# A change to a kernel

A Trainium2 kernel in Tile for eight cores. Each change is traced through the code before it is run; then its result is given, and at the end why.

## The inputs

From the reference program:

~~~python
kernel_name = 'mk_conv_seq_d2_conv_nchw256_r2_7018dc'
~~~

The reference program's inputs, by name, type and shape, before any split over the cores:

~~~text
x: bfloat16 [4, 128, 32, 32]
L0_conv_W_in1: bfloat16 [512, 128]
L0_conv_conv_w1: bfloat16 [256, 4]
L0_conv_conv_b1: bfloat16 [256]
L0_conv_W_x1: bfloat16 [40, 256]
L0_conv_W_dt1: bfloat16 [256, 8]
L0_conv_b_dt1: bfloat16 [256]
L0_conv_A_log1: bfloat16 [256, 16]
L0_conv_D_skip1: bfloat16 [256]
L0_conv_W_out1: bfloat16 [128, 256]
L0_conv_W_in2: bfloat16 [512, 128]
L0_conv_conv_w2: bfloat16 [256, 4]
L0_conv_conv_b2: bfloat16 [256]
L0_conv_W_x2: bfloat16 [40, 256]
L0_conv_W_dt2: bfloat16 [256, 8]
L0_conv_b_dt2: bfloat16 [256]
L0_conv_A_log2: bfloat16 [256, 16]
L0_conv_D_skip2: bfloat16 [256]
L0_conv_W_out2: bfloat16 [128, 256]
L1_conv_gamma0: bfloat16 [128]
L1_conv_beta0: bfloat16 [128]
L1_conv_w0: bfloat16 [128, 128, 3, 3]
L1_conv_gamma1: bfloat16 [128]
L1_conv_beta1: bfloat16 [128]
L1_conv_w1: bfloat16 [128, 128, 3, 3]
~~~

## The kernel

This version passes the check below. Parts that the changes do not touch are left out, as marked.

~~~python
import numpy as np
import ml_dtypes
import concourse.bass as bass
import concourse.tile as tile
from concourse import mybir
from concourse.masks import make_identity
from concourse.replica_groups import PhysicalAddress, get_dma_mask_from_physical, logical_to_physical_core_id
BF = mybir.dt.bfloat16
F32 = mybir.dt.float32
ACT = mybir.ActivationFunctionType
ALU = mybir.AluOpType
G8 = [list(range(8))]
CORES = ("core_a", "core_b", "hbm")
def input_shard_spec():
    return {"x": (None, CORES, None, None)}
def kernel(tc, ins, outs):
    nc = tc.nc
    out = outs[0]
    PSUM = bass.MemoryType.PSUM
    bfnp = ml_dtypes.bfloat16
    rows = np.arange(128)
    mx_np = np.zeros((128, 2, 16, 16), np.float32)
# ... lines 23 to 29 left out
    for lb in range(4):
# ... lines 31 to 41 left out
    with (
        tc.tile_pool(name="cst", bufs=1) as cst,
        tc.tile_pool(name="wk", bufs=1) as wk,
        tc.tile_pool(name="dr", bufs=1, space=bass.MemoryType.DRAM) as dr,
    ):
        pid_act = nc.scalar.partition_id()
        pid_dve = nc.vector.partition_id()
        ident = cst.tile([128, 128], BF, name="ident")
        make_identity(nc, ident[:])
        xtok = wk.tile([128, 4, 128], BF, name="xtok")
        win = [cst.tile([128, 4, 128], BF, name=f"win{m}") for m in range(2)]
        cw = [cst.tile([128, 2, 4], BF, name=f"cw{m}") for m in range(2)]
        cb = [cst.tile([128, 2], BF, name=f"cb{m}") for m in range(2)]
        wx = [cst.tile([40, 256], BF, name=f"wx{m}") for m in range(2)]
        wdt = [cst.tile([128, 2, 8], BF, name=f"wdt{m}") for m in range(2)]
        bdt = [cst.tile([128, 256], BF, name=f"bdt{m}") for m in range(2)]
        alog = [cst.tile([128, 2, 16], BF, name=f"alog{m}") for m in range(2)]
        dsk = [cst.tile([128, 2], BF, name=f"dsk{m}") for m in range(2)]
        wout = [cst.tile([128, 256], BF, name=f"wout{m}") for m in range(2)]
        cwt = [cst.tile([128, 1152], BF, name=f"cwt{i}") for i in range(2)]
        mx = cst.tile([128, 2, 256], BF, name="mx")
        cmk = cst.tile([128, 8], BF, name="cmk")
        gm = cst.tile([128, 2, 4, 16], F32, name="gm")
        hm = cst.tile([128, 2], F32, name="hm")
        gb = cst.tile([128, 4], BF, name="gb")
        def W(n, m):
            return ins[f"L0_conv_{n}{m + 1}"]
# ... lines 69 to 86 left out
        par = cst.tile([128, 2, 2, 2], F32, name="par")
        aexp = cst.tile([128, 2, 32], F32, name="aexp")
        arep = cst.tile([128, 2, 2, 8, 16], BF, name="arep")
        abc = cst.tile([128, 2, 256], BF, name="abc")
        cwf = cst.tile([128, 2, 8], F32, name="cwf")
        gbf = cst.tile([128, 4], F32, name="gbf")
        onesE = cst.tile([128, 128], F32, name="onesE")
        one1 = cst.tile([128, 128], BF, name="one1")
        xT = wk.tile([128, 560], BF, name="xT")
        xS = wk.tile([128, 4, 128], BF, name="xS")
        xP = wk.tile([128, 4, 2, 8, 8], BF, name="xP")
        xcY = wk.tile([128, 2, 2, 4, 2, 8, 8], BF, name="xcY")
        perm = cst.tile([128, 2, 8, 8], BF, name="perm")
        wcT = cst.tile([128, 2, 2, 4, 128], BF, name="wcT")
        wzT = cst.tile([128, 2, 2, 128], BF, name="wzT")
        wxT = cst.tile([128, 2, 2, 40], BF, name="wxT")
        wxC = cst.tile([128, 2, 2, 8, 16], BF, name="wxC")
        wdtT = cst.tile([8, 2, 2, 128], BF, name="wdtT")
        wdd = cst.tile([128, 2, 2, 2, 128], BF, name="wdd")
        woT = cst.tile([128, 2, 2, 128], BF, name="woT")
        diagD = cst.tile([128, 2, 2, 128], BF, name="diagD")
        diagC = wk.tile([128, 2, 2, 4, 128], BF, name="diagC")
        sgn = cst.tile([128, 2, 1152], BF, name="sgn")
        esum = cst.tile([128, 2], F32, name="esum")
        ejk = cst.tile([128, 128], F32, name="ejk")
        cT = cst.tile([128, 2, 9, 128], BF, name="cT")
        eb = cst.tile([128, 2], F32, name="eb")
        enE = cst.tile([128, 1], F32, name="enE")
        gam1 = cst.tile([128, 1], F32, name="gam1")
        xc = wk.tile([128, 2, 2, 512], BF, name="xc")
        zs = wk.tile([128, 2, 4, 256], BF, name="zs")
        dt = wk.tile([128, 2, 4, 256], BF, name="dt")
        uT = wk.tile([128, 2, 4, 256], BF, name="uT")
        bcT = wk.tile([128, 2, 4, 32], BF, name="bcT")
        bc2 = wk.tile([128, 2, 4, 16], F32, name="bc2")
        cbs = wk.tile([128, 2, 4], F32, name="cbs")
        dcb = wk.tile([128, 2, 4, 128], BF, name="dcb")
        zz = wk.tile([128, 520], BF, name="zz")
        idr = cst.tile([128, 128, 16], BF, name="idr")
        BM8 = [[wk.tile([128, 8, 256], BF, name=f"bm8{m}{i}") for i in range(2)] for m in range(2)]
        BD = [dr.tile([2, 128, 1040], BF, name=f"bd{m}") for m in range(2)]
        cm = wk.tile([128, 2, 8, 4, 2, 4, 8], BF, name="cm")
        xs = wk.tile([128, 4, 128], BF, name="xs")
        st = wk.tile([128, 4, 2], F32, name="st")
        sqj = wk.tile([128, 128], F32, name="sqj")
        big = wk.tile([128, 4736], BF, name="big")
        s128 = wk.tile([128, 3], F32, name="s128")
        sall = wk.tile([128, 9, 4], F32, name="sall")
        fall = [wk.tile([128, 8, 256], BF, name=f"fall{i}") for i in range(2)]
        xpad = wk.tile([128, 36, 34], BF, name="xpad")
        ypad = wk.tile([128, 18, 34], BF, name="ypad")
        hmx = cst.tile([128, 2, 2, 32], BF, name="hmx")
        sm = cst.tile([128, 12], F32, name="sm")
        ep0 = cst.tile([16, 3], F32, name="ep0")
        mhalf = cst.tile([128, 1], F32, name="mhalf")
        s16 = cst.tile([16, 3], F32, name="s16")
        bns = cst.tile([128, 2, 6], F32, name="bns")
        sv = cst.tile([128, 4], F32, name="sv")
        sg = cst.tile([128, 4], F32, name="sg")
        hx = cst.tile([128, 2, 2, 32], BF, name="hx")
        hy = cst.tile([128, 2, 32], BF, name="hy")
        res = wk.tile([128, 512], BF, name="res")
        fo = wk.tile([128, 2, 256], BF, name="fo")
        dm = wk.tile([128, 512], BF, name="dm")
        cmkf = cst.tile([128, 8], F32, name="cmkf")
        AE = [wk.tile([128, 4, 512], BF, name=f"ae{m}") for m in range(2)]
# ... lines 153 to 171 left out
        scp = tc.alloc_tile_pool(name="scp", bufs=1)
        AT = {}
        DD = {}
        MODE = ["P", "P"]
        def aload(m, lb, t0=0, t1=8):
            if (m, lb) not in AT:
                AT[m, lb] = scp.tile([128, 8, 512], BF, name=f"a{m}", tag=f"a{m}", bufs=3)
            a = AT[m, lb]
            nc.sync.dma_start(
                out=a[:, t0:t1, :].rearrange("p t f -> p (t f)"),
                in_=DD[m][lb, :, 2 * t0 : 2 * t1, :].rearrange("s a d -> s (a d)").unsqueeze(1).broadcast_to([8, 16, (t1 - t0) * 512]),
            )
        def amul(eng, m, lb, t0, t1):
            a = AT[m, lb][:, t0:t1, :].rearrange("p t (q d) -> p (t q) d", q=2)
            eng.tensor_tensor(a, a, abc[:, m, :].unsqueeze(1).broadcast_to([128, 2 * (t1 - t0), 256]), op=ALU.mult)
        def aexpo(m, lb, t0, t1):
            a = AT[m, lb][:, t0:t1, :]
            nc.scalar.activation(a, a, ACT.Exp)
        def bload(m, lb):
            bdv = BD[m][:]
            for j in range(2):
                nc.sync.dma_start(
                    out=BM8[m][lb % 2][64 * j : 64 * j + 64, 4 * j : 4 * j + 4, :].rearrange("p t f -> p (t f)"),
                    in_=bass.AP(tensor=bdv.tensor, offset=bdv.offset + ((lb % 2) * 128 + 64 * j) * 1040, ap=[[1024, 64], [1, 1024]]),
                )
        def bmake(m, lb):
            nc.vector.tensor_tensor(
                BM8[m][lb % 2][:].rearrange("p t (a n) -> p (t a) n", n=16),
                idr[:],
                bcT[:, m, lb, 0:16].unsqueeze(1).broadcast_to([128, 128, 16]),
                op=ALU.mult,
            )
        def bwrite(m, lb):
            bdv = BD[m][:]
            nc.sync.dma_start(
                out=bass.AP(tensor=bdv.tensor, offset=bdv.offset + (lb % 2) * 128 * 1040, ap=[[1040, 128], [1, 16]]),
                in_=bcT[:, m, lb, 0:16],
            )
        with tc.tile_pool(name="ps", bufs=1, space=PSUM) as ps, tc.tile_pool(name="sc", bufs=1) as sc:
            turn = {"x": 0, "t": 0}
            PT = {}
            def xtag():
                turn["x"] += 1
                return f"h{turn['x'] % 2}"
            def ttag():
                turn["t"] += 1
                return ("tr", "o")[turn["t"] % 2]
            def warm(n, tr=False):
                wu = ps.tile([128, 512], F32, name="wu", tag="tr" if tr else xtag(), bufs=1 if tr else 2)
                for _ in range(n):
                    nc.tensor.matmul(wu[:], dm[:, 0:128], dm[:], start=True, stop=True)
            def warm2(n):
                wu = ps.tile([128, 512], F32, name="wu", tag="y", bufs=2)
                for _ in range(n):
                    nc.tensor.matmul(wu[:], dm[:, 0:128], dm[:], start=True, stop=True)
            def px(m, k):
                p = ps.tile([128, 512], F32, name="px", tag=xtag(), bufs=2)
                for j in range(4):
                    nc.tensor.matmul(p[:], wcT[:, m, k, j, :], xT[:, j * 16 : j * 16 + 512], start=(j == 0), stop=(j == 3))
                nc.scalar.activation(xc[:, m, k, :], p[:], ACT.Silu, bias=par[:, m, 0, k : k + 1])
            def diagc(m):
                nc.vector.tensor_copy(cwf[:, m, :], cw[m][:].rearrange("p k j -> p (k j)"))
                for k in range(2):
                    for j in range(4):
                        if m == 0 and k == 1:
                            nc.scalar.activation(diagC[:, m, k, j, :], ident[:], ACT.Copy, scale=cwf[:, m, k * 4 + j : k * 4 + j + 1])
                        else:
                            nc.vector.tensor_scalar(diagC[:, m, k, j, :], ident[:], cwf[:, m, k * 4 + j : k * 4 + j + 1], None, op0=ALU.mult)
            def pw(m, k):
                p = ps.tile([128, 512], F32, name="pw", tag="y", bufs=2)
                nc.tensor.matmul(p[:], win[m][:, k, :], diagC[:, m, k, :, :].rearrange("p j c -> p (j c)"), start=True, stop=True)
                w = wcT[:, m, k, :, :].rearrange("p j c -> p (j c)")
                if m == 0:
                    nc.scalar.activation(w, p[:], ACT.Copy)
                else:
                    nc.vector.tensor_copy(w, p[:])
            def wdt_t(m):
                ptd = ps.tile([8, 2, 128], BF, name="ptd", tag=ttag(), bufs=1)
                for k in range(2):
                    nc.tensor.transpose(ptd[:, k, :], wdt[m][:, k, :], ident[:])
                nc.vector.tensor_copy(wdtT[:, m, :, :], ptd[:])
            def wx_t(m):
                ptx = ps.tile([128, 2, 40], BF, name="ptx", tag=ttag(), bufs=1)
                for k in range(2):
                    nc.tensor.transpose(ptx[:, k, :], wx[m][:, k:256:2], ident[0:40, 0:40])
                nc.vector.tensor_copy(wxT[:, m, :, :], ptx[:])
                nc.vector.tensor_copy(wxC[:, m, :, :, :], wxT[:, m, :, 24:40].unsqueeze(2).broadcast_to([128, 2, 8, 16]))
            def pdd(m):
                p = ps.tile([128, 512], F32, name="pdd", tag="y", bufs=2)
                for k in range(2):
                    nc.tensor.matmul(p[:, k * 256 : (k + 1) * 256], wx[m][0:8, k:256:2], wdtT[:, m, :, :].rearrange("r k d -> r (k d)"), start=True, stop=True)
                nc.vector.tensor_copy(wdd[:, m, :, :, :].rearrange("p a b d -> p (a b d)"), p[:])
            def a_rep(m):
                nc.gpsimd.tensor_scalar(
                    arep[:, m, :, :, :],
                    aexp[:, m, :].rearrange("p (k n) -> p k n", k=2).unsqueeze(2).broadcast_to([128, 2, 8, 16]),
                    -1.0,
                    None,
                    op0=ALU.mult,
                )
            def a_t(m):
                pta = ps.tile([128, 2, 128], BF, name="pta", tag=ttag(), bufs=1)
                for k in range(2):
                    nc.tensor.transpose(pta[:, k, :], arep[:, m, k, :, :].rearrange("p s n -> p (s n)"), ident[:])
                nc.vector.tensor_copy(abc[:, m, :], pta[:].rearrange("p k d -> p (k d)"))
            def wz_t(m):
                ptz = ps.tile([128, 2, 128], BF, name="ptz", tag=ttag(), bufs=1)
                for k in range(2):
                    nc.tensor.transpose(ptz[:, k, :], win[m][:, 2 + k, :], ident[:])
                nc.vector.tensor_copy(wzT[:, m, :, :], ptz[:])
            def pz(m, h):
                p = ps.tile([128, 2, 256], F32, name="pz", tag=xtag(), bufs=2)
                for i in range(2):
                    lb = 2 * h + i
                    nc.tensor.matmul(p[:, i, :], xP[:, lb, :, :, :].rearrange("c q t s -> c (q t s)"), wzT[:, m, :, :].rearrange("p k d -> p (k d)"), start=(i == 0), stop=(i == 1), skip_group_check=True)
                nc.scalar.activation(zs[:, m, 2 * h : 2 * h + 2, :], p[:], ACT.Silu)
            def xproj(m):
                pb = ps.tile([128, 4, 32], F32, name="pb", tag="y", bufs=2)
                for lb in range(4):
                    for k in range(2):
                        nc.tensor.matmul(pb[:, lb, :], xc[:, m, k, lb * 128 : (lb + 1) * 128], wxT[:, m, k, 8:40], start=(k == 0), stop=(k == 1))
                nc.vector.tensor_copy(bcT[:, m, :, :], pb[:])
            def cmask_pe(m):
                pr = ps.tile([128, 512], F32, name="pr", tag=ttag(), bufs=1)
                PT["c", m] = pr
                for k in range(2):
                    nc.tensor.matmul(pr[:], wxC[:, m, k, :, :].rearrange("p s n -> p (s n)"), xc[:, m, k, :], start=(k == 0), stop=(k == 1))
            def cmask(m):
                prv = PT["c", m][:].rearrange("p (l b e q s) -> p b l e q s", b=4, e=2, q=2, s=8)
                for tp in range(4):
                    nc.vector.tensor_tensor(
                        cm[:, m, :, tp, :, tp, :].rearrange("p (l e) q s -> p l e q s", e=2),
                        prv[:, tp, :, :, :, :],
                        cmk[:].unsqueeze(1).unsqueeze(1).unsqueeze(1).broadcast_to([128, 4, 2, 2, 8]),
                        op=ALU.mult,
                    )
            def cmask_act(m):
                cv = cm[:]
                for s_ in range(8):
                    nc.scalar.activation(
                        bass.AP(tensor=cv.tensor, offset=cv.offset + 2048 * m + s_, ap=[list(cv.ap[0]), [512, 4], [72, 4], [256, 2], [32, 2]]),
                        PT["c", m][:, s_::8].rearrange("p (l b e q) -> p l b e q", l=4, b=4, e=2),
                        ACT.Copy,
                        scale=cmkf[:, s_ : s_ + 1],
                    )
            def xcy(m):
                for k in range(2):
                    for q in range(2):
                        nc.gpsimd.tensor_copy(
                            xcY[:, m, k, :, q, :, :].rearrange("c a (e b) s -> c a e b s", e=2),
                            xc[:, m, k, :].rearrange("c (a b e q s) -> c a e b q s", a=4, b=4, e=2, q=2)[:, :, :, :, q, :],
                        )
            def pdt(m, h):
                p = ps.tile([128, 2, 256], F32, name="pdt", tag=xtag(), bufs=2)
# ... lines 326 to 345 left out
            def dwrite(m, lb):
                nc.sync.dma_start(out=DD[m][lb, :, :, :].rearrange("s a d -> a s d"), in_=dt[:, m, lb, :])
            def umul_pe(m, h):
                ptc = ps.tile([128, 2, 2, 128], BF, name="ptc", tag=ttag(), bufs=1)
                PT[m, h] = ptc
                for i in range(2):
                    for k in range(2):
                        lb = 2 * h + i
                        nc.tensor.transpose(ptc[:, i, k, :], xc[:, m, k, lb * 128 : (lb + 1) * 128], ident[:])
            def umul(m, h):
                nc.vector.tensor_tensor(
                    uT[:, m, 2 * h : 2 * h + 2, :],
                    dt[:, m, 2 * h : 2 * h + 2, :],
                    PT[m, h][:].rearrange("p a k d -> p a (k d)"),
                    op=ALU.mult,
                )
            def wo_pe(m):
                pto = ps.tile([128, 2, 128], BF, name="pto", tag=ttag(), bufs=1)
                PT["wo", m] = pto
                for k in range(2):
                    nc.tensor.transpose(pto[:, k, :], wout[m][:, k:256:2], ident[:])
            def wo_act(m):
                nc.scalar.activation(woT[:, m, :, :], PT["wo", m][:], ACT.Copy)
            def early(m, t):
                early_pe(m, t)
                early_dve(m, t)
            def early_pe(m, t):
                pfd = ps.tile([128, 2, 256], F32, name="pfd", tag="y", bufs=2)
                j = t // 2
                for q in range(2):
                    nc.tensor.matmul(
# ... lines 377 to 380 left out
                        stop=(q == 1),
                        skip_group_check=True,
                    )
                PT["e", m, t] = pfd
            def early_dve(m, t):
                pfd = PT["e", m, t]
                nc.vector.tensor_tensor(
                    AE[m][:, t, :].rearrange("p (q d) -> p q d", q=2),
                    pfd[:],
                    abc[:, m, :].unsqueeze(1).broadcast_to([128, 2, 256]),
                    op=ALU.mult,
                )
            def eexp(m, t):
                nc.scalar.activation(AE[m][:, t, :], AE[m][:, t, :], ACT.Exp)
            def dcbs(lb):
                for m in range(2):
                    if MODE[m] == "P":
                        nc.vector.tensor_scalar(dcb[:, m, lb, :], perm[:].rearrange("p q t s -> p (q t s)"), cbs[:, m, lb : lb + 1], None, op0=ALU.mult)
            for m in range(2):
                DD[m] = dr.tile([4, 8, 16, 256], BF, name=f"dd{m}")
# ... lines 401 to 404 left out
            pxt = ps.tile([128, 4, 128], BF, name="pxt", tag=ttag(), bufs=1)
            for b in range(4):
                nc.tensor.transpose(pxt[:, b, :], xtok[:, b, :], ident[:])
            nc.vector.tensor_copy(
                xT[:, 48:560].rearrange("c (l g b) -> c b g l", g=4, b=4),
# ... lines 410 to 422 left out
            for m in range(2):
                nc.gpsimd.tensor_copy(par[:, m, 1, :], dsk[m][:])
                for k in range(2):
                    nc.gpsimd.tensor_scalar(diagD[:, m, k, :], ident[:], par[:, m, 1, k : k + 1], None, op0=ALU.mult)
            big_ready = [nc.gpsimd.memset(big[:, 0:64], 0.0), nc.gpsimd.memset(big[:, 4160:4736], 0.0)]
            cc_open = tc.collective(replica_groups=G8, shared_outs=[big[:], s128[:], sall[:], fall[0][:], fall[1][:]], sems=7)
            cc = cc_open.__enter__()
            nc.gpsimd.tensor_copy(perm[:].rearrange("p q (e b) s -> p b e q s", e=2), ident[:].rearrange("p (b e q s) -> p b e q s", b=4, e=2, q=2))
            nc.gpsimd.tensor_copy(cmkf[:], cmk[:])
            pw(0, 0)
            wz_t(0)
            wz_t(1)
            pw(0, 1)
            nc.scalar.activation(ejk[:, 0:1], dm[:, 0:1], ACT.Silu)
            diagc(1)
            px(0, 0)
# ... lines 439 to 461 left out
            for m in range(2):
                if MODE[m] == "P":
                    nc.vector.tensor_tensor(bc2[:, m, :, :], bcT[:, m, :, 0:16], bcT[:, m, :, 16:32], op=ALU.mult)
                    nc.vector.tensor_reduce(cbs[:, m, :], bc2[:, m, :, :], axis=mybir.AxisListType.X, op=ALU.add)
            bmake(0, 0)
            bmake(1, 0)
# ... lines 468 to 478 left out
            cmask_pe(0)
            nc.scalar.activation(ejk[:, 0:1], dm[:, 0:1], ACT.Exp)
            xcy(0)
            xcy(1)
# ... lines 483 to 496 left out
                bload(m, 1)
            H = {}
            Y = {}
            BT = {}
            def bmat(m, l, h, last):
                lb, t = l // 8, l % 8
                for q in range(2):
                    nc.tensor.matmul(
                        h[:, q * 256 : (q + 1) * 256],
                        BM8[m][lb % 2][:, t, q * 128 : (q + 1) * 128],
                        uT[:, m, lb, :],
                        start=(q == 0),
                        stop=(last and q == 1),
                        skip_group_check=True,
                    )
            def bstep(m, l):
                if l > 31 or (MODE[m] == "P" and l > 30):
                    return
                h = ps.tile([128, 512], F32, name=f"h{m}", tag=f"h{m}", bufs=2)
                if MODE[m] == "P":
                    H[m, l] = h[:]
                    bmat(m, l, h, l == 0)
                else:
                    bmat(m, l, h, True)
                    bt = sc.tile([128, 512], BF, name=f"b{m}", tag=f"b{m}", bufs=8)
                    H[m, l] = bt[:]
                    nc.scalar.activation(bt[:], h[:], ACT.Copy)
            def av(m, l):
                lb, t = l // 8, l % 8
                return AE[m][:, t, :] if l < 4 else AT[m, lb][:, t, :]
            def mstep(m, l):
                a = av(m, l)
                nc.vector.tensor_tensor(a, a, H[m, l - 1], op=ALU.mult)
                if l < 31 and MODE[m] == "P":
                    nc.tensor.matmul(H[m, l], ident[:], a, start=False, stop=True, skip_group_check=True)
            def hstep(m, l):
                if MODE[m] == "S":
                    nc.vector.tensor_tensor(H[m, l], av(m, l), H[m, l], op=ALU.add)
            def ypair(m, l):
                lb, b = l // 8, (l % 8) // 2
                for e in range(2):
# ... lines 538 to 540 left out
                    for q in range(2):
                        g = 2 * q + e
                        nc.tensor.matmul(
                            Y[lb][32 * g : 32 * g + 32, m, :],
                            cm[:, m, 2 * lb + e, b, q, :, :].rearrange("p a s -> p (a s)"),
                            a[:, q * 256 : (q + 1) * 256],
                            start=False,
                            stop=(b == 3 and e == 1 and q == 1),
                            skip_group_check=True,
                            tile_position=(0, 32 * g),
                        )
            def yinit(lb):
                y = ps.tile([128, 2, 256], F32, name="y", tag="y", bufs=2)
                Y[lb] = y
                for m in range(2):
                    for k in range(2):
                        nc.tensor.matmul(y[:, m, k * 128 : (k + 1) * 128], xcY[:, m, k, lb, :, :, :].rearrange("d q t s -> d (q t s)"), diagD[:, m, k, :], start=(m == 0 and k == 0), stop=False, skip_group_check=True)
                    if MODE[m] == "P":
                        nc.tensor.matmul(y[:, m, :], dcb[:, m, lb, :], uT[:, m, lb, :], start=False, stop=False, skip_group_check=True)
            YGS = {}
            def op_gate(lb):
                yg = sc.tile([128, 4, 128], BF, name="yg", tag="yg", bufs=2)
                YGS[lb] = yg
                nc.vector.tensor_tensor(yg[:].rearrange("p (m k) d -> p m (k d)", m=2), Y[lb][:], zs[:, :, lb, :], op=ALU.mult)
            def op_trans(lb):
                pyt = ps.tile([128, 4, 128], BF, name="pyt", tag="tr", bufs=1)
                for i in range(4):
                    nc.tensor.transpose(pyt[:, i, :], YGS[lb][:, i, :], ident[:])
                PT["y", lb] = pyt
            def op_ygt(lb):
                pyt = PT["y", lb]
                ygT = sc.tile([128, 4, 128], BF, name="ygT", tag="ygT", bufs=2)
                nc.scalar.activation(
                    ygT[:].rearrange("p i (q s b e) -> p (i q) e b s", q=2, b=4, e=2),
                    pyt[:].rearrange("p i (q e b s) -> p (i q) e b s", q=2, b=4, e=2),
                    ACT.Copy,
                )
                YGS[lb] = ygT
            def op_out(lb):
                po = ps.tile([128, 128], F32, name="po", tag="o", bufs=1)
                nc.tensor.matmul(po[:], xS[:, lb, :], ident[:], start=True, stop=False)
                for i in range(4):
                    nc.tensor.matmul(po[:], YGS[lb][:, i, :], woT[:, i // 2, i % 2, :], start=False, stop=(i == 3))
                PT["o", lb] = po
            def op_send(lb):
                po = PT["o", lb]
                nc.scalar.activation(xs[:, lb, :], po[:], ACT.Copy, accum_out=st[:, lb, 0:1])
                incs.append(
                    cc.remote_dma_broadcast_einops(
                        big[lb::4, 64:4160].rearrange("p (b t f) -> p b t f", b=4, t=8),
                        xs[:, lb, :],
                        remote_sem=cc.sems[0],
                        repeat="R (g b t) f -> S (R g) b t f",
                        sizes={"b": 4, "t": 8},
                    )
                )
                nc.scalar.activation(sqj[:], po[:], ACT.Square, accum_out=st[:, lb, 1:2])
            def unit(U):
                r = U % 8
                return r % 2, 1 + U // 8, (r // 2) * 2, (r // 2) * 2 + 2
            def cv_sgn(i):
                nc.scalar.activation(sgn[:, i, :], cwt[i][:], ACT.Sign)
            def cv_trans(i, g):
                sv_ = sgn[:, i, :].rearrange("o (i a) -> o a i", a=9)
                pcw = ps.tile([128, 3, 128], BF, name="pcw", tag=f"h{g % 2}" if i == 0 else ("h1", "tr", "h1")[g], bufs=1 if i and g == 1 else 2)
                for j in range(3):
                    nc.tensor.transpose(pcw[:, j, :], sv_[:, g * 3 + j, :], ident[:])
                if g == 1:
                    nc.vector.tensor_copy(cT[:, i, g * 3 : g * 3 + 3, :], pcw[:])
                else:
                    nc.scalar.activation(cT[:, i, g * 3 : g * 3 + 3, :], pcw[:], ACT.Copy)
            PEE = {}
            def cv_mean_pe(i):
                sv_ = sgn[:, i, :].rearrange("o (i a) -> o a i", a=9)
                wv_ = cwt[i][:].rearrange("o (i a) -> o a i", a=9)
                pee = ps.tile([128, 128], F32, name="pee", tag=("o", "tr")[i], bufs=1)
                PEE[i] = pee
                for j in range(9):
                    nc.tensor.matmul(pee[:], sv_[:, j, :], wv_[:, j, :], start=(j == 0), stop=(j == 8))
            def cv_mean(i):
                nc.vector.scalar_tensor_tensor(ejk[:], PEE[i][:], 1.0, ident[:], op0=ALU.mult, op1=ALU.mult, accum_out=esum[:, i : i + 1])
            def cv_fin_pe():
                PEE[2] = ps.tile([128, 2], F32, name="pe", tag="o", bufs=1)
                nc.tensor.matmul(PEE[2][:], onesE[:], esum[:], start=True, stop=True)
            def cv_fin():
                nc.vector.tensor_copy(eb[:], PEE[2][:])
                nc.vector.tensor_scalar(enE[:], eb[:, 0:1], eb[:, 0:1], 1.0e-30, op0=ALU.mult, op1=ALU.max)
                nc.vector.reciprocal(enE[:], enE[:])
                nc.vector.tensor_scalar(sall[:, 8, 2:3], enE[:], 8.0e-5, None, op0=ALU.mult)
            dve_x = {l: [] for l in range(40)}
            pe_x = {l: [] for l in range(40)}
            act_x = {l: [] for l in range(40)}
            pool_x = {l: [] for l in range(40)}
            sp_x = {l: [] for l in range(40)}
            for t in (4, 6):
                pool_x[0].append(lambda t=t: amul(nc.gpsimd, 0, 0, t, t + 2))
                if t == 4:
                    dve_x[1].append(lambda t=t: amul(nc.vector, 1, 0, t, t + 2))
                else:
                    pool_x[0].append(lambda t=t: amul(nc.gpsimd, 1, 0, t, t + 2))
                for m in range(2):
                    act_x[t - 2].append(lambda m=m, t=t: aexpo(m, 0, t, t + 2))
            act_x[9].append(
                lambda: nc.scalar.activation(
                    xS[:].rearrange("c a (s t) -> c a t s", t=8),
                    xT[:, 48:560].rearrange("c (a t s) -> c a t s", a=4, t=8),
                    ACT.Copy,
                )
            )
            DVU = {2: 7, 4: 9, 6: 11, 8: 13, 14: 19, 20: 23, 22: 27}
            for U in range(24):
                u = unit(U)
                if U in DVU:
                    dve_x[DVU[U]].append(lambda u=u: amul(nc.vector, *u))
                    act_x[DVU[U] + 1].append(lambda u=u: aexpo(*u))
                else:
                    pool_x[max(U - 1, 0)].append(lambda u=u: amul(nc.gpsimd, *u))
                    act_x[U + 5].append(lambda u=u: aexpo(*u))
            for lb in range(3):
                l0 = 8 * lb + 8
                dve_x[l0].append(lambda lb=lb: op_gate(lb))
                pe_x[l0 + 3].append(lambda lb=lb: op_trans(lb))
                act_x[l0 + 4].append(lambda lb=lb: op_ygt(lb))
                pe_x[l0 + 5].append(lambda lb=lb: op_out(lb))
                act_x[l0 + 6].append(lambda lb=lb: op_send(lb))
                pe_x[l0].append(lambda lb=lb: yinit(lb + 1))
            for m in range(2):
                for h in range(2):
                    sp_x[1 + h].append(lambda m=m, h=h: aload(m, 2, 4 * h, 4 * h + 4))
# ... lines 670 to 674 left out
                sp_x[17].append(lambda m=m: nc.sync.dma_start(out=cwt[m][:], in_=ins[f"L1_conv_w{m}"][:, :, :, :].rearrange("o i a b -> o (i a b)")))
            for i in range(2):
                act_x[25 + 3 * i].append(lambda i=i: cv_sgn(i))
            pool_x[30].append(lambda: [nc.gpsimd.memset(fall[0][:], 0.0), nc.gpsimd.memset(fall[1][:], 0.0)])
            pool_x[24].append(lambda: [nc.gpsimd.memset(xpad[:], 0.0), nc.gpsimd.memset(ypad[:], 0.0)])
            def small_prep():
                nc.gpsimd.tensor_copy(gbf[:], gb[:])
                nc.gpsimd.memset(ep0[:], 0.0)
                nc.gpsimd.memset(ep0[:, 1:2], 1e-5)
                nc.gpsimd.memset(mhalf[:], -0.5)
                nc.gpsimd.memset(sall[:, 8, :], 0.0)
                nc.gpsimd.tensor_scalar(gam1[:], gbf[:, 2:3], 8.0**0.5, None, op0=ALU.mult)
                nc.gpsimd.tensor_copy(hmx[:].rearrange("p a b w -> p a (b w)"), hm[:].unsqueeze(2).broadcast_to([128, 2, 64]))
            def hm_load():
                pid_pool = nc.gpsimd.partition_id()
                nc.gpsimd.dma_start(out=hm[:], in_=hm_d[bass.ds(pid_pool, 1), :, :].rearrange("a p f -> (a p) f"))
            pool_x[23].append(hm_load)
            pool_x[25].append(small_prep)
            for m in range(2):
                pe_x[1 + 3 * m].append(lambda m=m: umul_pe(m, 1))
                dve_x[3 + 2 * m].append(lambda m=m: umul(m, 1))
                pe_x[7].append(lambda m=m: wo_pe(m))
                act_x[8 + m].append(lambda m=m: wo_act(m))
            for lb in range(1, 4):
                dve_x[8 * lb - 5].insert(0, lambda lb=lb: dcbs(lb))
            pe_x[2].append(lambda: yinit(0))
            pe_x[1].append(lambda: warm2(4))
            def run(q, l):
                for f in q[l]:
                    f()
            incs = []
            if True:
# ... lines 707 to 717 left out
                cmask_pe(1)
                run(pool_x, 0)
                for l in range(1, 32):
                    mstep(0, l)
# ... lines 722 to 730 left out
                    bstep(1, l + 1)
                    run(act_x, l)
                    run(dve_x, l)
                    if l >= 30:
                        for m in range(2):
                            ypair(m, 2 * l - 32)
                    elif l % 4 == 3:
                        for m in range(2):
                            ypair(m, l - 3)
                            ypair(m, l - 1)
                    run(pe_x, l)
                    run(pool_x, l)
                    run(sp_x, l)
                yg = sc.tile([128, 4, 128], BF, name="yg", tag="yg", bufs=2)
                ygT = sc.tile([128, 4, 128], BF, name="ygT", tag="ygT", bufs=2)
                for m in (1, 0):
                    nc.vector.tensor_tensor(yg[:, 2 * m : 2 * m + 2, :].rearrange("p k d -> p (k d)"), Y[3][:, m, :], zs[:, m, 3, :], op=ALU.mult)
                for m in (1, 0):
                    pyt = ps.tile([128, 2, 128], BF, name="pyt", tag="tr" if m else "o", bufs=1)
                    for k in range(2):
                        nc.tensor.transpose(pyt[:, k, :], yg[:, 2 * m + k, :], ident[:])
                    o_ = ygT[:, 2 * m : 2 * m + 2, :].rearrange("p i (q s b e) -> p (i q) e b s", q=2, b=4, e=2)
                    i_ = pyt[:].rearrange("p i (q e b s) -> p (i q) e b s", q=2, b=4, e=2)
                    if m:
                        nc.scalar.activation(o_, i_, ACT.Copy)
                    else:
                        nc.vector.tensor_copy(o_, i_)
                YGS[3] = ygT
                op_out(3)
                op_send(3)
                pst = ps.tile([16, 3], F32, name="pst", tag="y", bufs=2)
                for lb in range(3):
                    nc.tensor.matmul(pst[:, 0:2], gm[:, 0, lb, :], st[:, lb, :], start=(lb == 0), stop=False, skip_group_check=True)
                    nc.tensor.matmul(pst[:, 2:3], gm[:, 1, lb, :], st[:, lb, 0:1], start=False, stop=False, skip_group_check=True)
                cv_trans(0, 0)
                cv_trans(0, 1)
                nc.tensor.matmul(pst[:, 0:2], gm[:, 0, 3, :], st[:, 3, :], start=False, stop=False, skip_group_check=True)
                nc.tensor.matmul(pst[:, 2:3], gm[:, 1, 3, :], st[:, 3, 0:1], start=False, stop=True, skip_group_check=True)
                nc.vector.tensor_tensor(s16[:], pst[:], ep0[:], op=ALU.add)
                inc1 = cc.remote_dma_broadcast_einops(s128[:], s16[:], remote_sem=cc.sems[1], repeat="R p f -> S (R p) f")
                cc.wait_inc(cc.sems[0], sum(incs), acquire=[big[:]])
                cc.wait_inc(cc.sems[1], inc1, acquire=[s128[:]])
                cv_trans(0, 2)
                cv_mean_pe(0)
                cv_mean_pe(1)
                warm2(4)
                nc.vector.scalar_tensor_tensor(sm[:, 0:1], s128[:, 2:3], s128[:, 0:1], s128[:, 1:2], op0=ALU.mult, op1=ALU.add)
                nc.gpsimd.tensor_tensor(sm[:, 1:2], sm[:, 0:1], mhalf[:], op=ALU.pow)
                nc.vector.tensor_tensor(sm[:, 2:3], s128[:, 2:3], gbf[:, 0:1], op=ALU.mult)
                nc.vector.tensor_tensor(sm[:, 3:4], sm[:, 1:2], gbf[:, 0:1], op=ALU.mult)
                nc.vector.scalar_tensor_tensor(sm[:, 4:5], sm[:, 2:3], sm[:, 1:2], gbf[:, 1:2], op0=ALU.mult, op1=ALU.add)
                sc0, bi0 = sm[:, 3:4], sm[:, 4:5]
                for r0, r1 in ((2, 13), (13, 18)):
                    nc.scalar.activation(
                        xpad[:, r0:r1, 1:33],
                        big[:, bass.ds(pid_act * 512 + 32 * r0, 32 * (r1 - r0))].rearrange("p (r w) -> p r w", w=32),
                        ACT.Relu,
                        bias=bi0,
                        scale=sc0,
                    )
                halo = big[:, bass.ds(pid_dve * 512, 1152)].rearrange("p (g r w) -> p g r w", g=2, w=32)[:, :, 0:2, :]
                nc.vector.tensor_scalar(hx[:], halo, sc0, bi0, op0=ALU.mult, op1=ALU.add)
                for g in range(2):
                    nc.vector.scalar_tensor_tensor(xpad[:, 18 * g : 18 * g + 2, 1:33], hx[:, g, :, :], 0.0, hmx[:, g, :, :], op0=ALU.max, op1=ALU.mult)
                nc.vector.tensor_copy(res[:], big[:, bass.ds(pid_dve * 512 + 64, 512)])
                cv_mean(0)
                cv_mean(1)
                pc1 = []
                for i, (r0, r1) in enumerate(((0, 10), (10, 16))):
                    p = ps.tile([128, r1 - r0, 32], F32, name="pc1", tag="h0", bufs=2)
                    pc1.append(p)
                    for j in range(9):
                        dy, dx = j // 3, j % 3
                        nc.tensor.matmul(p[:], cT[:, 0, j, :], xpad[:, r0 + 1 + dy : r1 + 1 + dy, dx : dx + 32], start=(j == 0), stop=(j == 8))
                    nc.vector.bn_stats(bns[:, i, :], p[:].rearrange("p r w -> p (r w)"))
                cv_fin_pe()
                pch = ps.tile([128, 2, 32], F32, name="pch", tag="h1", bufs=2)
                for j in range(9):
                    dy, dx = j // 3, j % 3
                    nc.tensor.matmul(pch[:], cT[:, 0, j, :], xpad[:, dy : dy + 18 : 17, dx : dx + 32], start=(j == 0), stop=(j == 8))
                nc.vector.bn_aggr(sv[:, 0:2], bns[:])
                nc.vector.scalar_tensor_tensor(sv[:, 2:3], sv[:, 0:1], sv[:, 0:1], sv[:, 1:2], op0=ALU.mult, op1=ALU.add)
                nc.vector.tensor_scalar(sv[:, 3:4], sv[:, 0:1], -0.125, None, op0=ALU.mult)
                inc2 = cc.remote_dma_broadcast_einops(sall[:, 0:8, :], sv[:], remote_sem=cc.sems[2], repeat="R p f -> S p R f")
                cc.wait_inc(cc.sems[2], inc2, acquire=[sall[:]])
                cv_fin()
                for g in range(3):
                    cv_trans(1, g)
                warm2(8)
                nc.vector.tensor_reduce(sg[:], sall[:].rearrange("p r f -> p f r"), axis=mybir.AxisListType.X, op=ALU.add)
                nc.vector.scalar_tensor_tensor(sm[:, 6:7], sg[:, 0:1], sg[:, 3:4], sg[:, 2:3], op0=ALU.mult, op1=ALU.add)
                nc.gpsimd.tensor_tensor(sm[:, 7:8], sm[:, 6:7], mhalf[:], op=ALU.pow)
                nc.vector.tensor_tensor(sm[:, 8:9], sg[:, 3:4], gam1[:], op=ALU.mult)
                nc.vector.tensor_tensor(sm[:, 9:10], sm[:, 7:8], gam1[:], op=ALU.mult)
                nc.vector.scalar_tensor_tensor(sm[:, 10:11], sm[:, 8:9], sm[:, 7:8], gbf[:, 3:4], op0=ALU.mult, op1=ALU.add)
                sc1, bi1 = sm[:, 9:10], sm[:, 10:11]
                for i, (r0, r1) in enumerate(((1, 11), (11, 17))):
                    nc.scalar.activation(ypad[:, r0:r1, 1:33], pc1[i][:], ACT.Relu, bias=bi1, scale=sc1)
                nc.vector.tensor_scalar(hy[:], pch[:], sc1, bi1, op0=ALU.mult, op1=ALU.add)
                nc.vector.scalar_tensor_tensor(ypad[:, 0:18:17, 1:33], hy[:], 0.0, hmx[:, :, 0, :], op0=ALU.max, op1=ALU.mult)
                for h in range(2):
                    pc2 = ps.tile([128, 8, 32], F32, name="pc2", tag="h1", bufs=2)
                    for j in range(9):
                        dy, dx = j // 3, j % 3
                        nc.tensor.matmul(pc2[:], cT[:, 1, j, :], ypad[:, 8 * h + dy : 8 * h + dy + 8, dx : dx + 32], start=(j == 0), stop=(j == 8))
                    nc.vector.scalar_tensor_tensor(fo[:, h, :], pc2[:].rearrange("p r w -> p (r w)"), eb[:, 1:2], res[:, 256 * h : 256 * h + 256], op0=ALU.mult, op1=ALU.add)
                ov = out[:, :, :, :].rearrange("b c (a h r) w -> h a c b (r w)", a=2, h=2)
                man.__exit__(None, None, None)
                for h in range(2):
                    nc.scalar.dma_start(out=ov[h, 0, :, 0:1, :], in_=fo[:, h : h + 1, :])
                    for arm in tc.SwitchCoreId([mybir.EngineType.Pool], n=512):
                        rank = arm.logical % 8
                        if rank == 0:
                            cc.wait_inc(cc.sems[3 + h], 7 * 8, acquire=[fall[h][:]])
                        else:
                            dst = PhysicalAddress.from_phys(
                                logical_to_physical_core_id(arm.logical - rank, arm.node_id_4), node_id=arm.node_id_4
# ... lines 848 to 852 left out
                            cc.remote_dma(
                                fall[h][:, rank, :],
                                fo[:, h, :],
                                remote_sem=cc.sems[3 + h],
# ... lines 857 to 861 left out
                            if h == 1:
                                for i in range(2):
                                    cc.wait_inc(cc.sems[5 + i], 8, acquire=[fall[i][:]])
                    for a in range(2):
                        (nc.scalar if a else nc.sync).dma_start(out=ov[h, a, :, 1 - a :, :], in_=fall[h][:, 2 - a :: 2, :])
                cc_open.__exit__(None, None, None)
        scp.release()
~~~

## The check

Each version is built for the chip and then run in the instruction-level simulator with its race detector on. The run must end, and the outputs must be finite and agree with the reference within bounds. A version can fail by a data race, a semaphore race, a deadlock, NaN or inf, wrong values, a read of memory that it has not written, or a refusal by the build. The simulator fills memory that was never written with NaN and refuses most reads of bytes that still belong to an earlier tile. Tile gives a tile its slot at its first write; tiles of one tag take their slots in the order in which the code first writes them, while other ready work may be reordered; a deadlock over slots is found when the kernel is built.

## Change 1, to the kernel above

~~~diff
--- before.py
+++ after.py
@@ -497,6 +497,7 @@
                 bload(m, 1)
             H = {}
             Y = {}
+            YT = {}
             BT = {}
             def bmat(m, l, h, last):
                 lb, t = l // 8, l % 8
@@ -541,7 +542,7 @@
                     for q in range(2):
                         g = 2 * q + e
                         nc.tensor.matmul(
-                            Y[lb][32 * g : 32 * g + 32, m, :],
+                            Y[lb][m][32 * g : 32 * g + 32, :],
                             cm[:, m, 2 * lb + e, b, q, :, :].rearrange("p a s -> p (a s)"),
                             a[:, q * 256 : (q + 1) * 256],
                             start=False,
@@ -549,19 +550,24 @@
                             skip_group_check=True,
                             tile_position=(0, 32 * g),
                         )
-            def yinit(lb):
-                y = ps.tile([128, 2, 256], F32, name="y", tag="y", bufs=2)
-                Y[lb] = y
-                for m in range(2):
+            def yinit(lb, ms=(0, 1)):
+                if lb < 3 or ms[0] == 0:
+                    Y[lb] = {}
+                if lb < 3:
+                    YT[lb] = ps.tile([128, 2, 256], F32, name="y", tag="y", bufs=2)
+                for m in ms:
+                    if lb == 3:
+                        YT[lb] = ps.tile([128, 2, 256], F32, name="y", tag="y", bufs=2)
+                    y = YT[lb][:, m, :]
+                    Y[lb][m] = y
                     for k in range(2):
-                        nc.tensor.matmul(y[:, m, k * 128 : (k + 1) * 128], xcY[:, m, k, lb, :, :, :].rearrange("d q t s -> d (q t s)"), diagD[:, m, k, :], start=(m == 0 and k == 0), stop=False, skip_group_check=True)
-                    if MODE[m] == "P":
-                        nc.tensor.matmul(y[:, m, :], dcb[:, m, lb, :], uT[:, m, lb, :], start=False, stop=False, skip_group_check=True)
+                        nc.tensor.matmul(y[:, k * 128 : (k + 1) * 128], xcY[:, m, k, lb, :, :, :].rearrange("d q t s -> d (q t s)"), diagD[:, m, k, :], start=((m == 0 or lb == 3) and k == 0), stop=False, skip_group_check=True)
+                    nc.tensor.matmul(y, dcb[:, m, lb, :], uT[:, m, lb, :], start=False, stop=False, skip_group_check=True)
             YGS = {}
             def op_gate(lb):
                 yg = sc.tile([128, 4, 128], BF, name="yg", tag="yg", bufs=2)
                 YGS[lb] = yg
-                nc.vector.tensor_tensor(yg[:].rearrange("p (m k) d -> p m (k d)", m=2), Y[lb][:], zs[:, :, lb, :], op=ALU.mult)
+                nc.vector.tensor_tensor(yg[:].rearrange("p (m k) d -> p m (k d)", m=2), YT[lb][:], zs[:, :, lb, :], op=ALU.mult)
             def op_trans(lb):
                 pyt = ps.tile([128, 4, 128], BF, name="pyt", tag="tr", bufs=1)
                 for i in range(4):
@@ -584,7 +590,10 @@
                 PT["o", lb] = po
             def op_send(lb):
                 po = PT["o", lb]
-                nc.scalar.activation(xs[:, lb, :], po[:], ACT.Copy, accum_out=st[:, lb, 0:1])
+                if lb < 3:
+                    nc.scalar.activation(xs[:, lb, :], po[:], ACT.Copy, accum_out=st[:, lb, 0:1])
+                else:
+                    nc.vector.scalar_tensor_tensor(xs[:, lb, :], po[:], 1.0, dm[:, 0:128], op0=ALU.mult, op1=ALU.add, accum_out=st[:, lb, 0:1])
                 incs.append(
                     cc.remote_dma_broadcast_einops(
                         big[lb::4, 64:4160].rearrange("p (b t f) -> p b t f", b=4, t=8),
@@ -605,7 +614,7 @@
                 pcw = ps.tile([128, 3, 128], BF, name="pcw", tag=f"h{g % 2}" if i == 0 else ("h1", "tr", "h1")[g], bufs=1 if i and g == 1 else 2)
                 for j in range(3):
                     nc.tensor.transpose(pcw[:, j, :], sv_[:, g * 3 + j, :], ident[:])
-                if g == 1:
+                if g == 1 and i == 0:
                     nc.vector.tensor_copy(cT[:, i, g * 3 : g * 3 + 3, :], pcw[:])
                 else:
                     nc.scalar.activation(cT[:, i, g * 3 : g * 3 + 3, :], pcw[:], ACT.Copy)
@@ -663,7 +672,11 @@
                 act_x[l0 + 4].append(lambda lb=lb: op_ygt(lb))
                 pe_x[l0 + 5].append(lambda lb=lb: op_out(lb))
                 act_x[l0 + 6].append(lambda lb=lb: op_send(lb))
-                pe_x[l0].append(lambda lb=lb: yinit(lb + 1))
+                if lb < 2:
+                    pe_x[l0].append(lambda lb=lb: yinit(lb + 1))
+                else:
+                    for m in range(2):
+                        pe_x[l0 + m].append(lambda m=m: yinit(3, (m,)))
             for m in range(2):
                 for h in range(2):
                     sp_x[1 + h].append(lambda m=m, h=h: aload(m, 2, 4 * h, 4 * h + 4))
@@ -675,8 +688,9 @@
                 sp_x[17].append(lambda m=m: nc.sync.dma_start(out=cwt[m][:], in_=ins[f"L1_conv_w{m}"][:, :, :, :].rearrange("o i a b -> o (i a b)")))
             for i in range(2):
                 act_x[25 + 3 * i].append(lambda i=i: cv_sgn(i))
-            pool_x[30].append(lambda: [nc.gpsimd.memset(fall[0][:], 0.0), nc.gpsimd.memset(fall[1][:], 0.0)])
+            pool_x[24].append(lambda: [nc.gpsimd.memset(fall[0][:], 0.0), nc.gpsimd.memset(fall[1][:], 0.0)])
             pool_x[24].append(lambda: [nc.gpsimd.memset(xpad[:], 0.0), nc.gpsimd.memset(ypad[:], 0.0)])
+            act_x[29].append(lambda: nc.scalar.activation(ejk[:, 0:1], dm[:, 0:1], ACT.Sqrt))
             def small_prep():
                 nc.gpsimd.tensor_copy(gbf[:], gb[:])
                 nc.gpsimd.memset(ep0[:], 0.0)
@@ -743,15 +757,21 @@
                     run(sp_x, l)
                 yg = sc.tile([128, 4, 128], BF, name="yg", tag="yg", bufs=2)
                 ygT = sc.tile([128, 4, 128], BF, name="ygT", tag="ygT", bufs=2)
-                for m in (1, 0):
-                    nc.vector.tensor_tensor(yg[:, 2 * m : 2 * m + 2, :].rearrange("p k d -> p (k d)"), Y[3][:, m, :], zs[:, m, 3, :], op=ALU.mult)
-                for m in (1, 0):
-                    pyt = ps.tile([128, 2, 128], BF, name="pyt", tag="tr" if m else "o", bufs=1)
-                    for k in range(2):
-                        nc.tensor.transpose(pyt[:, k, :], yg[:, 2 * m + k, :], ident[:])
-                    o_ = ygT[:, 2 * m : 2 * m + 2, :].rearrange("p i (q s b e) -> p (i q) e b s", q=2, b=4, e=2)
+                for i0, i1 in ((0, 2), (2, 3), (3, 4)):
+                    m, k0, n = i0 // 2, i0 % 2, i1 - i0
+                    nc.vector.tensor_tensor(
+                        yg[:, i0:i1, :].rearrange("p k d -> p (k d)"),
+                        Y[3][m][:, k0 * 128 : (k0 + n) * 128],
+                        zs[:, m, 3, k0 * 128 : (k0 + n) * 128],
+                        op=ALU.mult,
+                    )
+                for i0, i1, tag in ((0, 2, "o"), (2, 3, "tr"), (3, 4, "h0")):
+                    pyt = ps.tile([128, i1 - i0, 128], BF, name="pyt", tag=tag, bufs=2 if tag == "h0" else 1)
+                    for i in range(i0, i1):
+                        nc.tensor.transpose(pyt[:, i - i0, :], yg[:, i, :], ident[:])
+                    o_ = ygT[:, i0:i1, :].rearrange("p i (q s b e) -> p (i q) e b s", q=2, b=4, e=2)
                     i_ = pyt[:].rearrange("p i (q e b s) -> p (i q) e b s", q=2, b=4, e=2)
-                    if m:
+                    if i1 < 4:
                         nc.scalar.activation(o_, i_, ACT.Copy)
                     else:
                         nc.vector.tensor_copy(o_, i_)
@@ -763,20 +783,21 @@
                     nc.tensor.matmul(pst[:, 0:2], gm[:, 0, lb, :], st[:, lb, :], start=(lb == 0), stop=False, skip_group_check=True)
                     nc.tensor.matmul(pst[:, 2:3], gm[:, 1, lb, :], st[:, lb, 0:1], start=False, stop=False, skip_group_check=True)
                 cv_trans(0, 0)
-                cv_trans(0, 1)
                 nc.tensor.matmul(pst[:, 0:2], gm[:, 0, 3, :], st[:, 3, :], start=False, stop=False, skip_group_check=True)
                 nc.tensor.matmul(pst[:, 2:3], gm[:, 1, 3, :], st[:, 3, 0:1], start=False, stop=True, skip_group_check=True)
                 nc.vector.tensor_tensor(s16[:], pst[:], ep0[:], op=ALU.add)
                 inc1 = cc.remote_dma_broadcast_einops(s128[:], s16[:], remote_sem=cc.sems[1], repeat="R p f -> S (R p) f")
                 cc.wait_inc(cc.sems[0], sum(incs), acquire=[big[:]])
                 cc.wait_inc(cc.sems[1], inc1, acquire=[s128[:]])
+                cv_trans(0, 1)
                 cv_trans(0, 2)
                 cv_mean_pe(0)
                 cv_mean_pe(1)
-                warm2(4)
+                warm2(2)
                 nc.vector.scalar_tensor_tensor(sm[:, 0:1], s128[:, 2:3], s128[:, 0:1], s128[:, 1:2], op0=ALU.mult, op1=ALU.add)
-                nc.gpsimd.tensor_tensor(sm[:, 1:2], sm[:, 0:1], mhalf[:], op=ALU.pow)
                 nc.vector.tensor_tensor(sm[:, 2:3], s128[:, 2:3], gbf[:, 0:1], op=ALU.mult)
+                nc.vector.reciprocal(sm[:, 5:6], sm[:, 0:1])
+                nc.scalar.activation(sm[:, 1:2], sm[:, 5:6], ACT.Sqrt)
                 nc.vector.tensor_tensor(sm[:, 3:4], sm[:, 1:2], gbf[:, 0:1], op=ALU.mult)
                 nc.vector.scalar_tensor_tensor(sm[:, 4:5], sm[:, 2:3], sm[:, 1:2], gbf[:, 1:2], op0=ALU.mult, op1=ALU.add)
                 sc0, bi0 = sm[:, 3:4], sm[:, 4:5]
@@ -819,20 +840,29 @@
                 warm2(8)
                 nc.vector.tensor_reduce(sg[:], sall[:].rearrange("p r f -> p f r"), axis=mybir.AxisListType.X, op=ALU.add)
                 nc.vector.scalar_tensor_tensor(sm[:, 6:7], sg[:, 0:1], sg[:, 3:4], sg[:, 2:3], op0=ALU.mult, op1=ALU.add)
-                nc.gpsimd.tensor_tensor(sm[:, 7:8], sm[:, 6:7], mhalf[:], op=ALU.pow)
                 nc.vector.tensor_tensor(sm[:, 8:9], sg[:, 3:4], gam1[:], op=ALU.mult)
+                nc.vector.reciprocal(sm[:, 11:12], sm[:, 6:7])
+                nc.scalar.activation(sm[:, 7:8], sm[:, 11:12], ACT.Sqrt)
                 nc.vector.tensor_tensor(sm[:, 9:10], sm[:, 7:8], gam1[:], op=ALU.mult)
                 nc.vector.scalar_tensor_tensor(sm[:, 10:11], sm[:, 8:9], sm[:, 7:8], gbf[:, 3:4], op0=ALU.mult, op1=ALU.add)
                 sc1, bi1 = sm[:, 9:10], sm[:, 10:11]
-                for i, (r0, r1) in enumerate(((1, 11), (11, 17))):
-                    nc.scalar.activation(ypad[:, r0:r1, 1:33], pc1[i][:], ACT.Relu, bias=bi1, scale=sc1)
+                for i, r0, r1 in ((0, 4, 11), (0, 1, 4), (1, 11, 17)):
+                    nc.scalar.activation(ypad[:, r0:r1, 1:33], pc1[i][:, r0 - 1 - 10 * i : r1 - 1 - 10 * i, :], ACT.Relu, bias=bi1, scale=sc1)
                 nc.vector.tensor_scalar(hy[:], pch[:], sc1, bi1, op0=ALU.mult, op1=ALU.add)
                 nc.vector.scalar_tensor_tensor(ypad[:, 0:18:17, 1:33], hy[:], 0.0, hmx[:, :, 0, :], op0=ALU.max, op1=ALU.mult)
                 for h in range(2):
                     pc2 = ps.tile([128, 8, 32], F32, name="pc2", tag="h1", bufs=2)
-                    for j in range(9):
-                        dy, dx = j // 3, j % 3
-                        nc.tensor.matmul(pc2[:], cT[:, 1, j, :], ypad[:, 8 * h + dy : 8 * h + dy + 8, dx : dx + 32], start=(j == 0), stop=(j == 8))
+                    for r0, r1 in ((4, 8), (0, 4)) if h == 0 else ((0, 8),):
+                        for j in range(9):
+                            dy, dx = j // 3, j % 3
+                            nc.tensor.matmul(
+                                pc2[:, r0:r1, :],
+                                cT[:, 1, j, :],
+                                ypad[:, 8 * h + r0 + dy : 8 * h + r1 + dy, dx : dx + 32],
+                                start=(j == 0),
+                                stop=(j == 8),
+                                skip_group_check=True,
+                            )
                     nc.vector.scalar_tensor_tensor(fo[:, h, :], pc2[:].rearrange("p r w -> p (r w)"), eb[:, 1:2], res[:, 256 * h : 256 * h + 256], op0=ALU.mult, op1=ALU.add)
                 ov = out[:, :, :, :].rearrange("b c (a h r) w -> h a c b (r w)", a=2, h=2)
                 man.__exit__(None, None, None)
~~~

### Trace

1. Hunks in order.
 - `YT = {}`, `ypair`, `yinit(lb, ms)`, `op_gate`: block 3's accumulator becomes two tiles of tag `y` (bufs=2), one per m. `Y[lb]` becomes a dict of APs.
 - `op_send`: for lb 3 the copy and row sum move from ACT to DVE, with `dm` as addend.
 - `cv_trans`: the evacuation for i=1, g=1 moves to ACT.
 - `yinit(3, ...)` runs at pe_x[24] and pe_x[25].
 - The `fall` memset moves from pool_x[30] to pool_x[24]; a dummy Sqrt joins act_x[29].
 - Tail gate and transposes: three pieces, tags `o`, `tr`, `h0`.
 - `cv_trans(0, 1)` moves behind the two `wait_inc` calls; `warm2(4)` becomes `warm2(2)`.
 - Both Pool `pow` steps become DVE reciprocal plus ACT Sqrt, through sm columns 5 and 11.
 - `ypad` Relu: three pieces. `pc2` for h=0: two row halves.

2. Names in the accumulator. For lb 0 to 2, `ms=(0, 1)`: `Y[lb] = {}`, one tile, and `y = YT[lb][:, m, :]` is [128, 256]. For lb=3 the call with (0,) creates the dict and the first tile; the call with (1,) skips the reset because `ms[0]` is 1, allocates a second tile and sets `Y[3][1]`. The first `ypair` on block 3 comes at l=27 with steps 24 and 26, after both calls. `Y[lb][m][32 * g : 32 * g + 32, :]` is [32, 256], as before. Some lines of `ypair` are left out; its destination is printed. The dropped `MODE` test changes nothing with `MODE = ["P", "P"]`.

3. Accumulate bits. For lb 0 to 2 only m=0, k=0 starts, as before. For lb=3 each tile has its own start at k=0, which clears the bits of its bank on all quadrants; k=1 finds clear bits at its columns and overwrites; `dcb` and the pairs then add. Tile m=1 uses columns 256 to 511 of a separate bank. Could a start for m=1 wipe m=0's partial sum? Two live tiles hold different banks, so it cannot. The unwritten halves are never read: the tail reads `Y[3][m]`, and `op_gate`, which reads all of `YT[lb][:]`, runs only for lb 0 to 2.

4. Slots of `y`. y0 and y1 are first written at l=2 and l=8. y2 at l=16 takes y0's slot, free since the gate at 8. At l=24, y3a takes y1's slot, gated at 16. At l=25, y3b takes y2's, whose gate ran in dve_x[24]; block 2's last pairs ran at l=23, before that gate. `pst` then needs y3a released by the m=0 gate, and `warm2(2)` needs y3b's slot, released by the two m=1 gates. None of those gates depends on `pst`, so no cycle forms.

5. Tail pieces. (0,2) gives m=0, columns 0:256; (2,3) gives m=1, 0:128; (3,4) gives m=1, 128:256. All four `yg` rows are written before their transposes. Tag `h0` is otherwise last held by H[0, 29] and H[0, 30], whose last reader is `mstep(0, 31)`. After `pyt` come `cv_trans(0, 0)`, `cv_trans(0, 2)` and two `pc1`; each earlier holder is evacuated by a copy that needs nothing later. `po` takes `o` after the ACT copy of piece 0. No tag gains a buffer: 2+2+2+1+1 = 8 banks.

6. DVE send. One input is PSUM (`po`), the other SBUF, which VectorE allows. The result equals the old one only if `dm[:, 0:128]` is zero. Its fill is in left-out lines; printed uses are warm-up operands and dummy activations, so the value stays open. The accumulator of `scalar_tensor_tensor` is already used as a sum in `cv_mean`, with op1 mult, into F32; here `st` is F32 too. `st[:, 3, 0:1]` comes from DVE and `st[:, 3, 1:2]` from ACT, and both precede the `pst` matmuls by tracked dependencies. The two readers of `po` share a bank, which Tile serializes.

7. Memset of `fall`. Do any earlier readers exist? Printed uses are the collective's list, the final `remote_dma` and the `wait_inc`. Remote writes come only after the statistics exchanges, which lie after l=31; an earlier memset widens that margin.

8. Sqrt chain. sm has 12 columns; 5 and 11 have no other printed writer. Column 5 is written by the reciprocal before Sqrt reads it, column 1 by Sqrt before DVE reads it; likewise 11 and 7. The input was already required positive by the old power -0.5. The Trainium skill's page on ScalarE advises a VectorE reciprocal followed by Sqrt, and warns that the result is not fp32-exact: at most 58 ULP measured, negligible beside bf16. The dummy writes `ejk[:, 0:1]`, overwritten whole by `cv_mean`.

9. Can the new ACT step close a slot cycle? Tag `h1` late: `cv_trans(0, 1)`, `pch`, `cv_trans(1, 0)`, `cv_trans(1, 2)`, `pc2`. `pch` lives until `hy`, which needs `sc1`, which now needs an ACT Sqrt written behind the ACT copy of `cv_trans(1, 2)`. If that tile had to take `pch`'s slot, its copy would wait on `hy`. But slots come from a free pool, and `cv_trans(1, 0)`'s is released by its own copy. Even otherwise Sqrt is ready work that may go ahead of a copy that is not. The cycle stays open. `pc2` for h=1 may wait for `hy`, which does not need PE work behind it.

10. Moved `cv_trans(0, 1)`. Its operand `sgn` is from act_x[25]; its `h1` slot frees after the recurrence. Its DVE copy feeds cT 3 to 5 before `pc1`. For i=1, g=1 the slot `tr` follows PEE[1], read by `cv_mean(1)` earlier.

11. Convolution split. Relu slices: (0,4,11) reads pc1[0] rows 3:10, (0,1,4) rows 0:3, (1,11,17) pc1[1] rows 0:6; the union is ypad 1 to 16. For h=0, rows 4:8 read ypad 4 to 9, then rows 0:4 read 0 to 5. Does the second start destroy rows 4:8? The Trainium skill's PSUM page says that `first_mm` clears bits, not data, and the first group has finished all nine matmuls. The DVE read of the whole tile follows both. h=1 keeps (0, 8) and reads rows 8 to 17.

12. Weighing. No definite fault emerged. The riskiest new access is the second start into `pc2`, closed by bits-only clearing after a finished group; next is the Sqrt behind `cv_trans(1, 2)`, closed by the slot that `cv_trans(1, 0)` frees. The residue is the unseen fill of `dm`, where a nonzero value would give wrong values. The forecast is a pass.

Verdict before the run: it passes the check (chance of passing: 82 in 100).

### Result

The version passed the check.

## Why change 1 passed

A near version failed with a data race:

~~~text
concourse.bass_interp.WorkerRaceCondition: Worker process crashed during simulation: 1 (exit code 1)
Worker 1 raised bass_rust.RaceCondition: Multi-core race on fall0_212: prior op issued by core 0, current op issued by core 4 (detected on core 0)
WRITE(fall0_212) without proper synchronization with prior op WRITE(fall0_212) which is core 0 Pool instruction #72, but this WRITE is only synchronized with core 0 Pool instructions through #71.
Prior Instruction I-1198 :  PL Memset out=[dt.bfloat16@fall0_212_set:[[2048, 128], [1, 2048]]] mode=Const constant=0  update:S[Pool_88]++1 layer=timed_kernel
[cut]
~~~

From that version to this one (the hunks that bear on the fault; 10 others are left out):

~~~diff
--- before.py
+++ after.py
@@ -676,5 +689,5 @@
             for i in range(2):
                 act_x[25 + 3 * i].append(lambda i=i: cv_sgn(i))
-            pool_x[30].append(lambda: [nc.gpsimd.memset(fall[0][:], 0.0), nc.gpsimd.memset(fall[1][:], 0.0)])
+            pool_x[24].append(lambda: [nc.gpsimd.memset(fall[0][:], 0.0), nc.gpsimd.memset(fall[1][:], 0.0)])
             pool_x[24].append(lambda: [nc.gpsimd.memset(xpad[:], 0.0), nc.gpsimd.memset(ypad[:], 0.0)])
             act_x[29].append(lambda: nc.scalar.activation(ejk[:, 0:1], dm[:, 0:1], ACT.Sqrt))
~~~

The fragile place is `fall`. Core 0 clears it on Pool, and other ranks later push into it with `cc.remote_dma`. That push needs a chain from core 0's memset to the sender. Time between them does not count, and `wait_inc` executes nothing.

The chain is the statistics broadcasts: a sender's `fo` depends on `sall`, which carries core 0's `sv`. In this kernel, which has no drain of Pool between, a Pool memset on core 0 is covered only if something feeding those sends waits for it or for a later Pool compute instruction.

At first the memsets stood in `pool_x[30]`, and the later Pool `pow` into `sm[:, 1:2]` fed `sc0`, `xpad`, the convolution and `sv`, so it carried them. This change removes both Pool `pow` calls.

The near version kept `pool_x[30]`, and the `ACT.Sqrt` line in the diff's context indicates that it too had replaced them. Its message shows the gap: the memset of `fall0_212` is Pool #72, and core 4's write is ordered only through #71. #71 is likely the last of `small_prep`, the `hmx` copy, which feeds `xpad`; the current op is likely core 4's `remote_dma`.

Here the memsets are in `pool_x[24]`, ahead of `small_prep` in `pool_x[25]`. `ep0` feeds `s16` and `hmx` feeds `xpad`, so both broadcasts carry the memsets. The rule comes from the message; the chain comes from the code.

On a chip. No chip run of this version is shown, and a pass in the simulator leaves that open.

The trace in hindsight. The forecast was right, but the place that mattered was closed by a wrong cause. Step 7 is false in "an earlier memset widens that margin": no margin orders it; `ep0` and `hmx`, later on Pool, do. Its "Printed uses are the collective's list, the final `remote_dma` and the `wait_inc`" omits the output `dma_start` reading `fall[h][:, 2 - a :: 2, :]`. Step 8 traced the replacement of `pow` only for values and for order within one core.

Step 12 is false in "The riskiest new access is the second start into `pc2`": it is the `fall` memset.

Step 6 left the fill of `dm` open; the pass shows that its value is acceptable to the check. Step 9's "Sqrt is ready work that may go ahead" does not hold here: inside the manual schedule ACT keeps the written order, with Sqrt behind the copy; the built program settles that no slot cycle exists.

To carry over. When a change removes an instruction from an engine's queue, check which earlier instructions on that queue were ordered before a peer's remote write only through it, and find the later instruction feeding a send to that peer that now covers them.
